# A change to a kernel

A Trainium2 kernel in raw Bass. Each change is traced through the code before it is run; then its result is given, and at the end why.

## The inputs

From the reference program:

~~~python
kernel_name = 'mk_flamingo_gated_d4_seqx_r8_027d01'
~~~

The reference program's inputs, by name, type and shape:

~~~text
x: float32 [32, 128, 128]
ctx_1024: float32 [32, 77, 128]
g_xattn: float32 [4]
g_ffn: float32 [4]
L0_xattn_Wq: float32 [128, 128]
L0_xattn_bq: float32 [128]
L0_xattn_Wk: float32 [128, 128]
L0_xattn_bk: float32 [128]
L0_xattn_Wv: float32 [128, 128]
L0_xattn_bv: float32 [128]
L0_xattn_Wo: float32 [128, 128]
L0_xattn_bo: float32 [128]
L0_ffn_router_w: float32 [8, 128]
L0_ffn_w1: float32 [8, 128, 512]
L0_ffn_w2: float32 [8, 512, 128]
L1_xattn_sim_alpha: float32 [1]
L1_xattn_sim_beta: float32 [1]
L1_ffn_router_w: float32 [8, 128]
L1_ffn_router_b: float32 [8]
L1_ffn_w1: float32 [8, 128, 512]
L1_ffn_b1: float32 [8, 512]
L1_ffn_w2: float32 [8, 512, 128]
L1_ffn_b2: float32 [8, 128]
L1_ffn_gamma: float32 [128]
L1_ffn_beta: float32 [128]
L2_xattn_Wq: float32 [128, 128]
L2_xattn_Wk: float32 [128, 128]
L2_xattn_Wv: float32 [128, 128]
L2_xattn_Wo: float32 [128, 128]
L2_ffn_m1: float32 [128, 64]
L2_ffn_m2: float32 [64, 8, 64]
L2_ffn_mb: float32 [8, 64]
L2_ffn_w1: float32 [128, 8, 64]
L2_ffn_w2: float32 [64, 8, 128]
L2_ffn_b2: float32 [128]
L3_xattn_gamma_media: float32 [128]
L3_xattn_beta_media: float32 [128]
L3_xattn_gamma_lat: float32 [128]
L3_xattn_beta_lat: float32 [128]
L3_xattn_Wq: float32 [128, 1024]
L3_xattn_bq: float32 [1024]
L3_xattn_Wkv: float32 [128, 2048]
L3_xattn_bkv: float32 [2048]
L3_xattn_Wo: float32 [1024, 128]
L3_xattn_bo: float32 [128]
L3_ffn_Wg: float32 [128, 8]
L3_ffn_Ws1: float32 [128, 256]
L3_ffn_Ws3: float32 [128, 256]
L3_ffn_Ws2: float32 [256, 128]
L3_ffn_We1: float32 [8, 128, 256]
L3_ffn_We3: float32 [8, 128, 256]
L3_ffn_We2: float32 [8, 256, 128]
~~~

## The kernel

This version passes the check below. Parts that the changes do not touch are left out, as marked.

~~~python
from contextlib import ExitStack
import concourse.bass as bass
from concourse import mybir
ALU = mybir.AluOpType
ACT = mybir.ActivationFunctionType
AX = mybir.AxisListType
F32 = mybir.dt.float32
BF16 = mybir.dt.bfloat16
F32R = mybir.dt.float32r
B = 32
S = 128
D = 128
KC = 77
HEADS = 16
DK = D // HEADS
HG = 4
NG = HEADS // HG
GB = 4
NGB = B // GB
GT = GB * S
# ... lines 21 to 26 left out
VPAD = D // HG + DK
# ... lines 28 to 37 left out
def wait(eng, sem, value):
    if isinstance(value, int) and value <= 0:
        return
    eng.wait_ge(sem, value)
# ... lines 42 to 70 left out
def allocate(nc, ctx):
    def sb(name, shape, dtype=F32):
        return ctx.enter_context(nc.sbuf_tensor(name, shape, dtype))
# ... lines 74 to 82 left out
    m.rstd = sb("x_rstd", [S, B])
    m.shift = sb("x_shift", [S, B])
# ... lines 85 to 89 left out
    m.ident = sb("identity", [128, 128])
    m.ident_bf = sb("identity_bf16", [128, 128], BF16)
    m.group_mask = sb("head_in_group_mask", [128, HG])
    m.gate = sb("tanh_gates", [128, 8])
    m.down = sb("descending_count", [128, 128])
    m.earlier = sb("earlier_rows", [128, 128], BF16)
# ... lines 96 to 105 left out
    m.psum = ctx.enter_context(nc.psum_tensor("psum", [128, 8, 512], F32))
# ... lines 107 to 109 left out
    m.bias_columns = sb("L0_bias_columns", [D, 3])
# ... lines 111 to 145 left out
def prepare(nc, ctx, m, a):
    def sem(name):
        return ctx.enter_context(nc.semaphore(name))
# ... lines 149 to 162 left out
    with nc.Block() as block:
# ... lines 164 to 174 left out
        def _(act):
# ... lines 176 to 185 left out
            act.dma_start(m.bias_columns[:, 0:1], column_of(a["L0_xattn_bq"])).then_inc(small_loaded, 16)
            act.dma_start(m.bias_columns[:, 1:2], column_of(a["L0_xattn_bk"])).then_inc(small_loaded, 16)
            act.dma_start(m.bias_columns[:, 2:3], column_of(a["L0_xattn_bv"])).then_inc(small_loaded, 16)
# ... lines 189 to 196 left out
            for u, w in enumerate((m.wq2, m.wk2, m.wv2, m.wo2)):
                nc.scalar.copy(w[:, :], m.psum[:, 0, u * D:(u + 1) * D]).then_inc(tr_read, 1)
            nc.scalar.copy(m.router_t[:, :], m.psum[:, 1, 0:E0]).then_inc(tr_read, 1)
            preload(nc, m, ACT.Sqrt)
        @block.gpsimd
        def _(pool):
            nc.gpsimd.memset(m.ident[:, :], 0.0).then_inc(blank, 1)
# ... lines 204 to 218 left out
            nc.gpsimd.affine_select(out=m.ident[:, :], in_=m.ident[:, :], compare_op=ALU.not_equal, fill=1.0,
                                    base=0, pattern=[[-1, 128]], channel_multiplier=1).then_inc(ident_ready, 1)
        @block.tensor
        def _(pe):
            pe.wait_ge(ident_ready, 1)
            for t in range(NT):
                pe.wait_ge(ctx_loaded[t * LOADS_X // NT], 16)
                for u in range(GB):
                    last = nc.tensor.transpose(m.psum[:, t % 8, u * KC:(u + 1) * KC], m.ctx[:, t * GB + u, :],
                                               m.ident[0:KC, 0:KC])
                last.then_inc(tr_done, 1)
            pe.wait_ge(w_loaded, 16 * 5)
            pe.wait_ge(tr_read, NT)
            for u in range(4):
                last = nc.tensor.transpose(m.psum[:, 0, u * D:(u + 1) * D], m.w2_raw[:, u, :], m.ident[:, :])
            last.then_inc(tr_done, 1)
            nc.tensor.transpose(m.psum[:, 1, 0:E0], m.router_raw[:, :], m.ident[0:E0, 0:E0]).then_inc(tr_done, 1)
        @block.vector
        def _(dve):
            dve.wait_ge(ident_ready, 1)
            nc.vector.tensor_copy(m.ident_bf[:, :], m.ident[:, :]).then_inc(identb_ready, 1)
            nc.vector.tensor_reduce(m.group_mask[:, :], m.ident[:, :].rearrange("p (j h d) -> p h j d", h=HG, d=DK),
# ... lines 241 to 250 left out
def preload(nc, m, func):
    column = next(m.unused_columns)
    nc.scalar.activation(m.unused[:, column:column + 1], m.one[:, 0:1], func)
# ... lines 254 to 266 left out
def rstd_of_x(nc, m, dve, sd_ready, rstd_ready, shift_ready, lo=0, hi=B, before=0, second=False):
    dve.wait_ge(sd_ready, before + 1)
    if second:
        rstd, shift, mean2, sd = m.rstd2[:, lo:hi], m.shift2[:, lo:hi], m.mean2_2[:, lo:hi], m.sd2[:, lo:hi]
    else:
        rstd, shift, mean2, sd = m.rstd[:, lo:hi], m.shift[:, lo:hi], m.mean2[:, lo:hi], m.sd[:, lo:hi]
    nc.vector.reciprocal(rstd, sd).then_inc(rstd_ready, 1)
    dve.wait_ge(rstd_ready, before + 1)
    nc.vector.scalar_tensor_tensor(shift, mean2, -0.5, rstd, ALU.mult, ALU.mult).then_inc(shift_ready, 1)
    dve.wait_ge(shift_ready, before + 1)
def head_attention(nc, m, sem, layer, w, r, clear):
    over_heads = layer == 2
    wq, wk, wv, wo = w
    n_rec = KC if over_heads else HEADS
    names = ("sd_ready rstd_ready shift_ready xn_ready xt_in_psum xt_ready proj_in_psum q_ready k_ready "
             "parts_ready var_ready scores_done negmax_ready shifted exp_ready sum_ready recip_ready probs_ready pt_in_psum "
             "ct_ready half_sums v_in_psum ot_in_psum ot_ready v_ready y_done x_done bias_added zeroed "
             "pt_read_0 pt_read_1 pt_read_2 pt_read_3 "
             "route_moments route_parts route_var route_sd route_rstd route_shift route_xn route_xt_in_psum route_xts route_logits route_logits_read "
             "route_exp_wanted route_exp route_link route_picked route_counted route_counts_read route_ranked route_known")
    s = {n: sem(f"{n}_{layer}") for n in names.split()}
    pt_read = [s[f"pt_read_{g}"] for g in range(NG)]
    gate = m.gate[:, layer:layer + 1]
    routes = r is not None
    EARLY = HBATCH - GB
    ROUTE, LATE = EARLY + 2, HBATCH + 2
    TRANSPOSE_STEPS = (ROUTE + 2, ROUTE + 3, ROUTE + 4, LATE + 1)
    LOGITS_STEPS = tuple(t + 2 for t in TRANSPOSE_STEPS)
    EXP = LOGITS_STEPS[-1]
    PICK, COUNT = EXP + 1, EXP + 3
    SCATTER = COUNT + 1
    PER_STEP = 3
    NORMALISE_STEPS = (ROUTE + 1, ROUTE + 2, ROUTE + 3, LATE + 1)
    looped = EARLY if routes else B - 2
    with ExitStack() as ctx:
        def sb(name, shape, dtype=F32):
            return ctx.enter_context(nc.sbuf_tensor(f"{name}_{layer}", shape, dtype))
        xn = sb("xn", [S, 2, D])
        xt = sb("xt", [D, 2, S])
        qt = sb("qt", [D, 2, S])
        ktm = sb("kt_masked", [D, 2, HG, KC])
        vpad = sb("v_padded", [KC, 2, HEADS, VPAD])
        e = sb("exp_scores", [S, 2, HEADS, KC])
        negmax = sb("negated_max", [S, 2, n_rec], BF16)
        total = sb("softmax_sum", [S, 2, n_rec])
        recip = sb("softmax_recip", [S, 2, n_rec])
        pt = sb("probs_transposed", [KC, HEADS, S])
        ot = sb("heads_out", [D, S])
        cts = sb("context_slot", [D, 2, KC])
        partial = sb("head_sums", [S, 14, KC]) if over_heads else None
        def scores_view():
            t = m.psum[:, 0:NG, 0:HG * KC]
            return t.rearrange("p j (h k) -> p k j h", k=KC) if over_heads else t.rearrange("p j (h k) -> p j h k", k=KC)
        def ahead(b, front):
            return front and not (isinstance(b, int) and b + 2 >= B)
        def per_row(t, par):
            return t[:, par, :] if over_heads else t[:, par, :].rearrange("p (j h) -> p j h", h=HG)
        with nc.Block() as block:
            if routes:
# ... lines 326 to 337 left out
            def _(pool):
                clear(pool)
                nc.gpsimd.memset(vpad[:, :, :, :], 0.0).then_inc(s["zeroed"], 1)
                def step(b, par, front, middle, back, tail):
                    if ahead(b, front):
                        wait(pool, s["v_in_psum"], b + 1)
                        nc.gpsimd.tensor_copy(cts[:, par, :], m.ctx_t[:, bass.ds((b + 2) * KC, KC)]).then_inc(s["ct_ready"], 1)
                    if front and layer == 0:
                        wait(pool, s["xn_ready"], b + 2)
                        nc.gpsimd.tensor_tensor(m.x[:, b + 1, :], m.x[:, b + 1, :], m.row_bo0[:, :],
                                                ALU.add).then_inc(s["bias_added"], 1)
                    if routes and isinstance(b, int) and b >= SCATTER:
# ... lines 350 to 352 left out
                        for pair in range((b - SCATTER) * PER_STEP, 2 * HBATCH if b == B + 1 else (b - SCATTER + 1) * PER_STEP):
                            nc.gpsimd.indirect_dma_start(m.sorted_x[0][:, :], bass.IndirectOffsetOnAxis(r.slot[:, 0, pair % 2, pair // 2:pair // 2 + 1], 0),
                                                         r.xn[:, pair // 2, :], None).then_inc(m.scattered[layer][0], 16)
                    if middle:
                        wait(pool, s["recip_ready"], b + 1)
                        for g in range(NG):
                            heads = slice(g * HG, (g + 1) * HG)
                            rec = recip[:, par, :].unsqueeze(1) if over_heads else recip[:, par, heads].unsqueeze(2)
                            nc.gpsimd.tensor_tensor(e[:, par, heads, :], e[:, par, heads, :], rec.to_broadcast([S, HG, KC]),
# ... lines 362 to 365 left out
            def _(act):
                act.wait_ge(s["var_ready"], 1)
                nc.scalar.activation(m.sd[:, :], m.var[:, :], ACT.Sqrt, bias=m.eps[:, 0:1]).then_inc(s["sd_ready"], 1)
                preload(nc, m, ACT.Exp)
                def copy_group(b, g):
                    wait(act, s["pt_in_psum"], (b - 1) * NG + g + 1)
                    wait(act, s["ot_in_psum"], b - 1)
                    nc.scalar.copy(pt[:, g * HG:(g + 1) * HG, :],
                                   m.psum[0:KC, 4 + g % 2, :].rearrange("p (h s) -> p h s", s=S)).then_inc(pt_read[g], 1)
# ... lines 375 to 380 stand in the diff
                        if layer == 0:
                            nc.scalar.activation(ot[:, :], m.psum[:, 7, 0:S], ACT.Identity,
# ... lines 383 to 407 stand in the diff
                        if layer == 0:
                            nc.scalar.activation(qt[:, nxt, :], m.psum[:, 6, S:2 * S], ACT.Identity,
# ... lines 410 to 423 stand in the diff
                        act.wait_ge(s["route_var"], 1 if at == ROUTE else 2)
                        nc.scalar.activation(m.sd2[:, lo:hi], m.var2[:, lo:hi], ACT.Sqrt, bias=m.eps[:, 0:1]).then_inc(s["route_sd"], 1)
                    if at == EXP:
                        act.wait_ge(s["route_exp_wanted"], 1)
                        nc.scalar.activation(r.probs[:, 0, :, :], r.probs[:, 0, :, :], ACT.Exp).then_inc(s["route_exp"], 1)
                pipeline4(act, step, looped=looped)
                preload(nc, m, ACT.Sqrt)
            @block.vector
            def _(dve):
# ... lines 433 to 436 left out
                    count_links[0] += 1
                    ins.then_inc(s["route_link"], 1)
                    dve.wait_ge(s["route_link"], count_links[0])
                def step(b, par, front, middle, back, tail):
                    nxt = 1 - par
                    at = b if routes and isinstance(b, int) else None
                    if middle:
                        wait(dve, s["scores_done"], b + 1)
# ... lines 445 to 450 stand in the diff
                            wait(dve, s["bias_added"], b - 1)
                        nc.vector.scalar_tensor_tensor(m.x[:, b - 2, :], m.psum[:, 7, S:2 * S], gate, m.x[:, b - 2, :],
                                                       ALU.mult, ALU.add).then_inc(s["x_done"], 1)
                    if at == EXP:
                        dve.wait_ge(s["route_logits"], PGROUPS)
                        raw = m.psum[:, 7, 256:256 + HBATCH * E0].rearrange("p (b e) -> p b e", e=E0)
                        link(nc.vector.tensor_reduce(r.top[:, 0, :], raw, AX.X, ALU.max))
                        nc.vector.tensor_tensor(r.probs[:, 0, :, :], raw, r.top[:, 0, :].unsqueeze(2).to_broadcast([S, HBATCH, E0]),
                                                ALU.subtract).then_inc(s["route_exp_wanted"], 1)
                    if at in (ROUTE, LATE):
                        lo, hi = (0, EARLY) if at == ROUTE else (EARLY, HBATCH)
                        dve.wait_ge(s["route_moments"], 1 if at == ROUTE else 2)
                        variance_of_x(nc, m, dve, s["route_parts"], s["route_var"], lo, hi, 0 if at == ROUTE else 1, True)
                    if at in (ROUTE + 1, LATE + 1):
                        lo, hi = (0, EARLY) if at == ROUTE + 1 else (EARLY, HBATCH)
                        rstd_of_x(nc, m, dve, s["route_sd"], s["route_rstd"], s["route_shift"], lo, hi, 0 if lo == 0 else 1, True)
                    if at in NORMALISE_STEPS:
                        g = NORMALISE_STEPS.index(at)
                        for n in range(g * GB, (g + 1) * GB):
                            ins = nc.vector.tensor_scalar(r.xn[:, n, :], m.x[:, n, :], m.rstd2[:, n:n + 1], m.shift2[:, n:n + 1], ALU.mult, ALU.add)
                        ins.then_inc(s["route_xn"], 1)
# ... lines 472 to 476 left out
                    if at == COUNT:
                        dve.wait_ge(s["route_counted"], 1)
                        nc.vector.tensor_copy(r.before[:, :, :], m.psum[:, 7, 256:256 + HBATCH * E0].rearrange("p (b e) -> p e b", e=E0)).then_inc(s["route_counts_read"], 1)
                        nc.vector.tensor_copy(r.total[:, :, :], m.psum[:, 7, 256 + HBATCH * E0:256 + 2 * HBATCH * E0].rearrange("p (b e) -> p e b", e=E0))\
                            .then_inc(s["route_counts_read"], 1)
                        dve.wait_ge(s["route_counts_read"], 2)
                        rank_pairs(nc, m, r, link)
                    if at == COUNT + 1:
                        slots_of_pairs(nc, m, r, 0, link, s["route_ranked"])
                    if at == COUNT + 2:
# ... lines 487 to 507 stand in the diff
                            wait(dve, s["sum_ready"], b)
                            nc.vector.tensor_tensor(partial[:, 0:8, :], e[:, par, 0:8, :], e[:, par, 8:16, :], ALU.add).then_inc(s["half_sums"], 1)
                            wait(dve, s["half_sums"], b * 3 + 1)
                            nc.vector.tensor_tensor(partial[:, 8:12, :], partial[:, 0:4, :], partial[:, 4:8, :], ALU.add).then_inc(s["half_sums"], 1)
                            wait(dve, s["half_sums"], b * 3 + 2)
                            nc.vector.tensor_tensor(partial[:, 12:14, :], partial[:, 8:10, :], partial[:, 10:12, :], ALU.add).then_inc(s["half_sums"], 1)
                            wait(dve, s["half_sums"], b * 3 + 3)
                            nc.vector.tensor_tensor(total[:, par, :], partial[:, 12, :], partial[:, 13, :], ALU.add).then_inc(s["sum_ready"], 1)
# ... lines 516 to 518 left out
                        wait(dve, s["probs_ready"], (b - 1) * NG)
                        nc.vector.reciprocal(recip[:, par, :], total[:, par, :]).then_inc(s["recip_ready"], 1)
                    if tail:
                        wait(dve, s["x_done"], b - 1)
                        moved = nc.vector.bn_stats(m.moments[:, b - 2, :], m.x[:, b - 2, :])
                        if at in (ROUTE - 1, LATE - 1):
                            moved.then_inc(s["route_moments"], 1)
                nc.vector.tensor_scalar(xn[:, 0, :], m.x[:, 0, :], m.rstd[:, 0:1], m.shift[:, 0:1], ALU.mult, ALU.add).then_inc(s["xn_ready"], 1)
                pipeline4(dve, step, looped=looped)
            @block.tensor
            def _(pe):
                def transposes(b, nxt, g):
                    if g >= 2:
# ... lines 532 to 539 stand in the diff
                    last.then_inc(s["pt_in_psum"], 1)
                def projections(b, par, nxt, front, middle):
                    if front:
                        wait(pe, s["xt_ready"], b + 2)
                    if middle:
                        wait(pe, s["ct_ready"], b + 1)
                        if not front:
                            wait(pe, s["k_ready"], b + 1)
                            wait(pe, s["v_ready"], b)
                        nc.tensor.matmul(m.psum[0:KC, 6, 3 * S:4 * S], cts[:, par, :], wv[:, :], start=True, stop=True).then_inc(s["v_in_psum"], 1)
                    if front:
                        nc.tensor.matmul(m.psum[:, 6, S:2 * S], wq[:, :], xt[:, nxt, :], start=True, stop=True)
                        wait(pe, s["ct_ready"], b + 2)
                        nc.tensor.matmul(m.psum[:, 6, 2 * S:2 * S + KC], wk[:, :], cts[:, nxt, :], start=True, stop=True)\
                            .then_inc(s["proj_in_psum"], 1)
# ... lines 555 to 560 stand in the diff
                        wait(pe, s["exp_ready"], b)
                        for j in range(NG):
                            rows = slice(32 * j, 32 * j + 32)
# ... lines 564 to 575 stand in the diff
                            g = LOGITS_STEPS.index(at)
                            pe.wait_ge(s["route_xts"], g + 1)
                            for t in range(GB):
                                mm = nc.tensor.matmul(m.psum[:, 7, 256 + (g * GB + t) * E0:256 + (g * GB + t + 1) * E0],
                                                      r.xts[:, g % 2 * GT + t * S:g % 2 * GT + (t + 1) * S], m.router_t[:, :], start=True, stop=True)
                            mm.then_inc(s["route_logits"], 1)
                        if at == COUNT:
                            pe.wait_ge(s["route_picked"], 1)
                            nc.tensor.matmul(m.psum[:, 7, 256:256 + HBATCH * E0], m.earlier[:, :], r.either[:, 0, :], start=True, stop=True)
# ... lines 585 to 632 stand in the diff
        def sb(name, shape, dtype=F32):
            return ctx.enter_context(nc.sbuf_tensor(f"{name}_ffn{layer}", shape, dtype))
        self.layer, self.packed = layer, packed
        self.w = sb("expert_weights_down", [128, E0, F0 // 128 * D]) if layer == 0 else None
        self.xn = sb("xn", [S, B, D])
        self.xts = sb("xt", [D, B * S if layer == 3 else 2 * GT])
        self.probs = sb("probs", [S, HALVES, HBATCH, E0])
        self.work, self.rec = sb("work", [S, HBATCH]), sb("weight_recip", [S, HBATCH])
        self.top = sb("top_probs", [S, 2, HBATCH])
# ... lines 642 to 644 left out
        self.before = sb("before_in_batch", [S, E0, HBATCH])
# ... lines 646 to 649 left out
        self.last = sb("expert_tiles_upto", [S, E0])
# ... lines 651 to 659 left out
def pick_first(nc, m, r, half, link):
    p, wide = r.probs[:, half, :, :], [S, HBATCH, E0]
    def spread(t):
        return t.unsqueeze(2).to_broadcast(wide)
# ... lines 664 to 671 left out
def pick_one(nc, m, r, half, k, link):
    p, wide, pk = r.probs[:, half, :, :], [S, HBATCH, E0], r.pick[:, k, :, :]
    def spread(t):
        return t.unsqueeze(2).to_broadcast(wide)
    down = m.down[:, 0:E0].unsqueeze(1).to_broadcast(wide)
# ... lines 677 to 689 left out
def weigh_experts(nc, m, r, half, link):
# ... lines 691 to 694 left out
    link(nc.vector.tensor_tensor(r.weight[:, half, :, :], r.top[:, :, :], r.rec[:, :].unsqueeze(1).to_broadcast([S, 2, HBATCH]), ALU.mult))
# ... lines 696 to 698 left out
def rank_pairs(nc, m, r, link):
# ... lines 700 to 705 left out
    link(nc.vector.tensor_tensor_scan(r.last[:, :], m.ones8[:, :], r.count[:, :], 0.0, ALU.mult, ALU.add))
    link(nc.vector.tensor_tensor(r.first[:, :], r.last[:, :], r.count[:, :], ALU.subtract))
    link(nc.vector.tensor_tensor(r.upto[:, :, :], r.upto[:, :, :], r.total[:, :, :], ALU.subtract))
    link(nc.vector.scalar_tensor_tensor(r.rank[:, :, :], r.first[:, :].unsqueeze(2).to_broadcast(by_expert), float(SUB), r.upto[:, :, :],
# ... lines 710 to 716 left out
def expert_of_tiles(nc, m, r, half, link, known):
    link(nc.vector.tensor_tensor(r.passed[:, :, :], m.tile_number[:, :].unsqueeze(2).to_broadcast([1, SUBS, E0]),
# ... lines 719 to 721 left out
def sparse_experts(nc, m, sem, layer, r, router_t, shared_weights, clear, out=None, tail=True):
# ... lines 723 to 742 left out
    with ExitStack() as ctx:
        def sb(name, shape, dtype=F32):
            return ctx.enter_context(nc.sbuf_tensor(f"{name}_ffn{layer}", shape, dtype))
        xn, xts, probs, top, either, slot, weight, expert = r.xn, r.xts, r.probs, r.top, r.either, r.slot, r.weight, r.expert
# ... lines 747 to 760 left out
        WANT, PICK, COUNT = 2, 3, 6
# ... lines 762 to 764 left out
        with nc.Block() as block:
            @block.sync
            def _(sync):
# ... lines 768 to 772 left out
                def load_weights(n):
# ... lines 774 to 778 left out
                    for u in range(TILE // SUB):
                        e = sync.value_load(expert[0:1, half, j * 2 + u:j * 2 + u + 1], min_val=0, max_val=E0 - 1)
                        sync.dma_start(w[:, k, u, :], r.packed[bass.ds(e, 1), :, 0:down_at].rearrange("o p c -> p (o c)")).then_inc(tile_loaded[k], 16)
# ... lines 782 to 808 left out
            def _(pool):
                clear(pool)
                for half in range(PLACED, HALVES):
                    pool.wait_ge(s["ranked"], half + 1 - PLACED)
                    for b in range(HBATCH):
                        for k in range(2):
                            nc.gpsimd.indirect_dma_start(m.sorted_x[half][:, :], bass.IndirectOffsetOnAxis(slot[:, half, k, b:b + 1], 0),
                                                         xn[:, half * HBATCH + b, :], None).then_inc(scattered[half], 16)
                for half in range(HALVES):
# ... lines 818 to 820 left out
                    for b in range(HBATCH if tail or half < HALVES - 1 else 0):
# ... lines 822 to 824 left out
                        for k in range(2):
                            nc.gpsimd.indirect_dma_start(yg[:, n % 4, k, :], None, m.sorted_y[half][:, :],
                                                         bass.IndirectOffsetOnAxis(slot[:, half, k, b:b + 1], 0)).then_inc(gathered[n % 4], 16)
            @block.scalar
            def _(act):
                act.wait_ge(s["var_ready"], 1)
                nc.scalar.activation(m.sd[:, :], m.var[:, :], ACT.Sqrt, bias=m.eps[:, 0:1]).then_inc(s["sd_ready"], 1)
                def copy_group(g):
                    act.wait_ge(s["xt_in_psum"], g + 1)
                    if g >= 2 and not shared:
                        act.wait_ge(s["logits_in_psum"], g - 1)
                    at = FIRST_GROUP + g if shared else g % 2
                    nc.scalar.copy(xts[:, at * GT:(at + 1) * GT], m.psum[:, 4 + (g if g < 2 else 3 - g), :]).then_inc(s["xts_ready"], 1)
# ... lines 838 to 842 left out
                for n in range(NTILES):
# ... lines 844 to 863 left out
                    if n == PICK:
                        act.wait_ge(s["exp_wanted"], 1)
                        nc.scalar.activation(probs[:, LAST, :, :], probs[:, LAST, :, :], ACT.Exp,
                                             scale=1.0 if layer == 0 else -1.0).then_inc(s["exp_ready"], 1)
# ... lines 868 to 879 left out
            def _(dve):
# ... lines 881 to 885 left out
                def normalise(g):
# ... lines 887 to 889 left out
                    ins.then_inc(s["xn_ready"], 1)
                def route_last(n):
                    p = probs[:, LAST, :, :]
                    raw = logits_at.rearrange("p (b e) -> p b e", e=E0)
                    if n == WANT:
                        dve.wait_ge(s["logits_in_psum"], PGROUPS)
                        if layer == 0:
                            link(nc.vector.tensor_reduce(top[:, 0, :], raw, AX.X, ALU.max))
                            nc.vector.tensor_tensor(p, raw, top[:, 0, :].unsqueeze(2).to_broadcast([S, HBATCH, E0]), ALU.subtract).then_inc(s["exp_wanted"], 1)
                        else:
                            nc.vector.tensor_copy(p, raw).then_inc(s["exp_wanted"], 1)
                    if n == PICK:
                        dve.wait_ge(s["exp_ready"], 1)
# ... lines 903 to 987 left out
            def _(pe):
                def group(g):
                    pe.wait_ge(s["xn_ready"], g + 1)
# ... lines 991 to 997 left out
                    mm.then_inc(s["xt_in_psum"], 1)
# ... lines 999 to 1009 left out
                def transposes(n):
                    pe.wait_ge(tile_loaded[n % DEPTH], 16 * LOADS * (n // DEPTH + 1))
                    if n >= 2:
                        pe.wait_ge(s["sorted_t_ready"], n - 1)
                    for u in range(TILE // 128):
                        mm = nc.tensor.transpose(m.psum[:, 6 + n % 2, u * 128:(u + 1) * 128], xs[:, n % DEPTH, u, :], m.ident[:, :])
                    mm.then_inc(s["sorted_t_in_psum"], 1)
# ... lines 1017 to 1114 left out
def competitive_attention(nc, m, sem, r, clear):
# ... lines 1116 to 1128 left out
    with ExitStack() as ctx:
        def sb(name, shape, dtype=F32):
            return ctx.enter_context(nc.sbuf_tensor(f"{name}_xattn1", shape, dtype))
        xn = sb("xn", [S, 2, GB, D])
        xt = sb("xt", [D, 2, GT])
# ... lines 1134 to 1143 left out
        with nc.Block() as block:
            @block.gpsimd
            def _(pool):
# ... lines 1147 to 1149 left out
                def gather(g):
                    for i in late_of(g):
                        n = B - HBATCH + i
                        wait(pool, s["late_combined"], i - 3)
                        for k in range(2):
                            nc.gpsimd.indirect_dma_start(r.gathered[:, n % 4, k, :], None, m.sorted_y[HALVES - 1][:, :],
                                                         bass.IndirectOffsetOnAxis(r.slot[:, HALVES - 1, k, i:i + 1], 0)).then_inc(m.gathered[0][n % 4], 16)
# ... lines 1157 to 1174 left out
            def _(act):
# ... lines 1176 to 1181 left out
                def step(g, par, front, middle, back):
# ... lines 1183 to 1189 left out
                    if front:
                        wait(act, s["xt_in_psum"], g)
# ... lines 1192 to 1196 left out
                        ins.then_inc(s["xn_ready"], 1)
                    if back:
                        wait(act, s["simt_in_psum"], g)
                        wait(act, s["y_done"], g - 1)
                        nc.scalar.copy(simt[:, :], m.psum[0:KC, 2, :]).then_inc(s["simt_ready"], 1)
                    if front:
                        wait(act, s["xt_in_psum"], g + 2)
                        wait(act, s["z_in_psum"], g)
                        nc.scalar.copy(xt[:, nxt, :], m.psum[:, 0, :]).then_inc(s["xt_ready"], 1)
                    if front:
# ... lines 1207 to 1209 left out
                        nc.scalar.activation(sv, m.psum[:, 1, 0:GB * KC], ACT.Exp,
                                             scale=minus_alpha_beta[:, 0:1], bias=minus_alpha_beta[:, 1:2]).then_inc(s["exp_ready"], 1)
                        wait(act, s["exp_ready"], g + 2)
# ... lines 1213 to 1216 left out
            def _(dve):
# ... lines 1218 to 1239 left out
                def step(g, par, front, middle, back):
# ... lines 1241 to 1250 left out
                    if back:
# ... lines 1252 to 1254 left out
                        nc.vector.tensor_scalar(tally[:, :, :].unsqueeze(3), agg[:, :, :, D:D + 1], 1.0, None, ALU.add).then_inc(s["back_link"], 1)
# ... lines 1256 to 1263 left out
                    if middle:
# ... lines 1265 to 1272 left out
                        nc.vector.tensor_tensor(pv, pv, code[:, :].unsqueeze(2).to_broadcast(wide), ALU.is_equal).then_inc(s["pick_ready"], 1)
                    if back:
# ... lines 1275 to 1277 left out
                        nc.vector.scalar_tensor_tensor(xg, m.psum[:, 5, :], gate, xg, ALU.mult, ALU.add).then_inc(s["x_done"], 1)
                        wait(dve, s["x_done"], g)
# ... lines 1280 to 1289 left out
            def _(pe):
                def step(g, par, front, middle, back):
# ... lines 1292 to 1304 left out
                    if front:
                        wait(pe, s["xn_ready"], g + 2)
                        wait(pe, s["xt_ready"], g + 1)
                        for t in range(GB):
                            mm = nc.tensor.transpose(m.psum[:, 0, t * S:(t + 1) * S], xn[:, nxt, t, :], m.ident[:, :])
                        mm.then_inc(s["xt_in_psum"], 1)
                    if front:
                        wait(pe, s["xt_ready"], g + 2)
                        wait(pe, s["exp_ready"], g + 1)
# ... lines 1314 to 1317 left out
                    if back:
                        wait(pe, s["back_link"], g * BACK)
                        wait(pe, s["simt_ready"], g)
                        wait(pe, s["x_done"], g - 1)
# ... lines 1322 to 1326 left out
def dense_feed_forward(nc, m, sem, clear):
# ... lines 1328 to 1332 left out
    with ExitStack() as ctx:
        def sb(name, shape, dtype=F32):
            return ctx.enter_context(nc.sbuf_tensor(f"{name}_ffn1", shape, dtype))
        xn = sb("xn", [S, 2, GB, D])
        xt = sb("xt", [D, 2, GT])
# ... lines 1338 to 1342 left out
        mean2, halves, var, sd, rstd, shift = (sb(n, [S, GB]) for n in ("z_mean2", "z_halves", "z_var", "z_sd", "z_rstd", "z_shift"))
        with nc.Block() as block:
            @block.gpsimd
            def _(pool):
                clear(pool)
                pool.wait_ge(s["rows_ready"], 2)
                def step(g, par, front, middle, back, tail):
                    nxt = 1 - par
                    wide = [S, GB, D]
                    if front:
                        wait(pool, s["xn_ready"], g + 2)
# ... lines 1354 to 1357 left out
                        nc.gpsimd.tensor_tensor(xv, xv, row_beta[:, :].unsqueeze(1).to_broadcast(wide), ALU.add).then_inc(s["moved"], 1)
                    if back:
                        zv, xv = z[:, nxt, :, :], m.x[:, bass.ds((g - 1) * GB, GB), :]
                        wait(pool, s["zn_ready"], g)
                        nc.gpsimd.tensor_tensor(zv, zv, row_gamma[:, :].unsqueeze(1).to_broadcast(wide), ALU.mult).then_inc(s["scaled"], 1)
                        wait(pool, s["scaled"], g)
                        wait(pool, s["moved"], g)
                        nc.gpsimd.tensor_tensor(xv, xv, zv, ALU.add).then_inc(s["x_done"], 1)
                pipeline4(pool, step, NGB)
            @block.scalar
            def _(act):
# ... lines 1369 to 1371 left out
                def step(g, par, front, middle, back, tail):
# ... lines 1373 to 1378 left out
                    if front:
                        wait(act, s["xt_in_psum"], g + 2)
                        nc.scalar.copy(xt[:, nxt, :], m.psum[:, 5, :]).then_inc(s["xt_ready"], 1)
# ... lines 1382 to 1387 left out
            def _(dve):
# ... lines 1389 to 1394 left out
                def step(g, par, front, middle, back, tail):
                    nxt = 1 - par
                    if front:
                        wait(dve, s["xt_in_psum"], g)
# ... lines 1399 to 1403 left out
                        ins.then_inc(s["xn_ready"], 1)
                    if back:
# ... lines 1406 to 1408 left out
                        wait(dve, s["x_done"], g - 2)
# ... lines 1410 to 1432 left out
                    if tail:
                        wait(dve, s["x_done"], g - 1)
# ... lines 1435 to 1438 left out
            def _(pe):
                pe.wait_ge(m.later_loaded, m.later_count)
                def step(g, par, front, middle, back, tail):
                    nxt = 1 - par
                    if middle:
                        wait(pe, s["xt_ready"], g + 1)
# ... lines 1445 to 1456 left out
                    if front:
                        wait(pe, s["xn_ready"], g + 2)
                        wait(pe, s["xt_ready"], g + 1)
                        for t in range(GB):
                            mm = nc.tensor.transpose(m.psum[:, 5, t * S:(t + 1) * S], xn[:, nxt, t, :], m.ident[:, :])
                        mm.then_inc(s["xt_in_psum"], 1)
                pipeline4(pe, step, NGB)
def controller_feed_forward(nc, m, sem, clear):
# ... lines 1465 to 1471 left out
    with ExitStack() as ctx:
        def sb(name, shape, dtype=F32):
            return ctx.enter_context(nc.sbuf_tensor(f"{name}_ffn2", shape, dtype))
        xn = sb("xn", [S, 2, D])
        xt = sb("xt", [D, 2, S])
# ... lines 1477 to 1483 left out
        with nc.Block() as block:
            @block.gpsimd
            def _(pool):
# ... lines 1487 to 1490 left out
                def step(b, par, front, middle, back, tail):
                    if front:
                        wait(pool, s["xn_ready"], b + 2)
# ... lines 1494 to 1502 left out
            def _(act):
                act.wait_ge(s["var_ready"], 1)
                nc.scalar.activation(m.sd[:, :], m.var[:, :], ACT.Sqrt, bias=m.eps[:, 0:1]).then_inc(s["sd_ready"], 1)
                def step(b, par, front, middle, back, tail):
                    nxt = 1 - par
                    if front:
                        wait(act, s["xt_in_psum"], b + 2)
# ... lines 1510 to 1579 left out
                        nc.tensor.transpose(m.psum[:, 0, 0:S], xn[:, nxt, :], m.ident[:, :]).then_inc(s["xt_in_psum"], 1)
# ... lines 1581 to 1604 left out
def latent_attention(nc, m, sem, r, clear):
# ... lines 1606 to 1614 left out
    SCALE = D ** -0.5
    with ExitStack() as ctx:
        def sb(name, shape, dtype=F32):
            return ctx.enter_context(nc.sbuf_tensor(f"{name}_xattn3", shape, dtype))
        wq, wkv, wo, b_rows, row_out, rows, c_moments = m.wq3, m.wkv3, m.wo3, m.b_rows3, m.row_out3, m.rows3, m.c_moments
        b_cols = sb("bias_columns", [D, 2, H3])
# ... lines 1621 to 1632 left out
        negmax = sb("negated_max", [S, 2, H3])
# ... lines 1634 to 1641 left out
        EARLY = HBATCH - GB
        ROUTE, LATE = EARLY + 1, HBATCH + 1
        TRANSPOSE_STEPS = (ROUTE + 2, ROUTE + 3, ROUTE + 4, LATE + 2)
# ... lines 1645 to 1650 left out
        with nc.Block() as block:
# ... lines 1652 to 1682 left out
            def _(act):
# ... lines 1684 to 1697 left out
                def step(b, par, front, middle, back):
# ... lines 1699 to 1707 left out
                    if isinstance(b, int) and b == RANK:
                        act.wait_ge(s["route_logits"], PGROUPS)
                        nc.scalar.activation(r.probs[:, 0, :, :], m.psum[:, 7, 384:384 + HBATCH * E0].rearrange("p (b e) -> p b e", e=E0), ACT.Exp,
                                             scale=-1.0).then_inc(s["route_exp"], 1)
# ... lines 1712 to 1717 left out
                    if middle:
                        wait(act, s["pt_in_psum"], (b - 1) * 4)
                        wait(act, s["recip_ready"], b - 1)
                        for h in range(H3):
                            if h % HH == 0:
                                wait(act, s["shift_bias_ready"], b * 2 + h // HH + 1)
                            ins = nc.scalar.activation(e[:, par, h, :], m.psum[:, h // HB, (h % HB) * KV:(h % HB + 1) * KV], ACT.Exp,
                                                       scale=SCALE, bias=shift_bias[:, par, h:h + 1], accum_out=total[:, par, h:h + 1])
# ... lines 1726 to 1810 left out
                        nc.vector.tensor_copy(r.before[:, :, :], m.psum[:, 5, 0:HBATCH * E0].rearrange("p (b e) -> p e b", e=E0)).then_inc(s["route_counts_read"], 1)
# ... lines 1812 to 1858 left out
            def _(pe):
# ... lines 1860 to 1886 left out
                def route_logits(g):
# ... lines 1888 to 2033 left out
~~~

## The check

Each version is built for the chip and then run in the instruction-level simulator with its race detector on. The run must end, and the outputs must be finite and agree with the reference within bounds. A version can fail by a data race, a semaphore race, a deadlock, NaN or inf, wrong values, a read of memory that it has not written, or a refusal by the build. The simulator fills memory that was never written with NaN and refuses most reads of bytes that still belong to an earlier tile.

## Change 1, to the kernel above

~~~diff
--- before.py
+++ after.py
@@ -375,6 +375,12 @@
                 def step(b, par, front, middle, back, tail):
                     nxt = 1 - par
                     at = b if routes and isinstance(b, int) else None
+                    if front:
+                        wait(act, s["xt_in_psum"], b + 2)
+                        wait(act, s["proj_in_psum"], b)
+                        nc.scalar.copy(xt[:, nxt, :], m.psum[:, 6, 0:S]).then_inc(s["xt_ready"], 1)
+                    if at is not None and at - 1 in (ROUTE, LATE):
+                        preload(nc, m, ACT.Exp)
                     if tail:
                         wait(act, s["ot_in_psum"], b - 1)
                         wait(act, s["y_done"], b - 2)
@@ -383,25 +389,13 @@
                                                  bias=m.bias_columns[:, 2:3]).then_inc(s["ot_ready"], 1)
                         else:
                             nc.scalar.copy(ot[:, :], m.psum[:, 7, 0:S]).then_inc(s["ot_ready"], 1)
-                    if at is not None and at - 1 in TRANSPOSE_STEPS:
-                        g = TRANSPOSE_STEPS.index(at - 1)
-                        act.wait_ge(s["route_xt_in_psum"], g + 1)
-                        wait(act, s["route_logits"], g - 1)
-                        nc.scalar.copy(r.xts[:, g % 2 * GT:(g % 2 + 1) * GT], m.psum[:, 4, :]).then_inc(s["route_xts"], 1)
-                    if front:
-                        wait(act, s["xt_in_psum"], b + 2)
-                        wait(act, s["proj_in_psum"], b)
-                        nc.scalar.copy(xt[:, nxt, :], m.psum[:, 6, 0:S]).then_inc(s["xt_ready"], 1)
-                    if at is not None and at - 1 in (ROUTE, LATE):
-                        preload(nc, m, ACT.Exp)
-                    if back:
-                        copy_group(b, 0)
-                        copy_group(b, 1)
-                    if middle:
-                        wait(act, s["shifted"], b + 1)
-                        wait(act, s["pt_in_psum"], (b - 1) * NG)
-                        nc.scalar.activation(e[:, par, :, :].rearrange("p (j h) k -> p j (h k)", h=HG),
-                                             m.psum[:, 0:NG, 0:HG * KC], ACT.Exp, scale=DK ** -0.5).then_inc(s["exp_ready"], 1)
+                    if middle:
+                        if isinstance(b, int) and b == 0:
+                            act.wait_ge(s["zeroed"], 1)
+                        wait(act, s["v_in_psum"], b + 1)
+                        wait(act, s["ot_in_psum"], b - 1)
+                        nc.scalar.copy(vpad[:, par, :, 0:DK], m.psum[0:KC, 6, 3 * S:4 * S].rearrange("p (h d) -> p h d", d=DK))\
+                            .then_inc(s["v_ready"], 1)
                     if front:
                         wait(act, s["proj_in_psum"], b + 2)
                         wait(act, s["scores_done"], b)
@@ -410,14 +404,20 @@
                                                  bias=m.bias_columns[:, 0:1]).then_inc(s["q_ready"], 1)
                         else:
                             nc.scalar.copy(qt[:, nxt, :], m.psum[:, 6, S:2 * S]).then_inc(s["q_ready"], 1)
-                    if middle:
-                        if isinstance(b, int) and b == 0:
-                            act.wait_ge(s["zeroed"], 1)
-                        wait(act, s["v_in_psum"], b + 1)
-                        wait(act, s["ot_in_psum"], b - 1)
-                        nc.scalar.copy(vpad[:, par, :, 0:DK], m.psum[0:KC, 6, 3 * S:4 * S].rearrange("p (h d) -> p h d", d=DK))\
-                            .then_inc(s["v_ready"], 1)
-                    if back:
+                    if back:
+                        copy_group(b, 0)
+                    if at in TRANSPOSE_STEPS:
+                        g = TRANSPOSE_STEPS.index(at)
+                        act.wait_ge(s["route_xt_in_psum"], g + 1)
+                        wait(act, s["route_logits"], g - 1)
+                        nc.scalar.copy(r.xts[:, g % 2 * GT:(g % 2 + 1) * GT], m.psum[:, 5, :]).then_inc(s["route_xts"], 1)
+                    if middle:
+                        wait(act, s["shifted"], b + 1)
+                        wait(act, s["pt_in_psum"], (b - 1) * NG)
+                        nc.scalar.activation(e[:, par, :, :].rearrange("p (j h) k -> p j (h k)", h=HG),
+                                             m.psum[:, 0:NG, 0:HG * KC], ACT.Exp, scale=DK ** -0.5).then_inc(s["exp_ready"], 1)
+                    if back:
+                        copy_group(b, 2)
                         copy_group(b, 3)
                     if at in (ROUTE, LATE):
                         lo, hi = (0, EARLY) if at == ROUTE else (EARLY, HBATCH)
@@ -445,6 +445,21 @@
                         wait(dve, s["shifted"], b - 1)
                         nc.vector.tensor_reduce(per_row(negmax, par), scores_view(), AX.XY if over_heads else AX.X,
                                                 ALU.max, negate=True).then_inc(s["negmax_ready"], 1)
+                    if front:
+                        wait(dve, s["proj_in_psum"], b + 2)
+                        wait(dve, s["scores_done"], b)
+                        kin = m.psum[:, 6, 2 * S:2 * S + KC].unsqueeze(1).to_broadcast([D, HG, KC])
+                        mask = m.group_mask[:, :].unsqueeze(2).to_broadcast([D, HG, KC])
+                        nc.vector.scalar_tensor_tensor(ktm[:, nxt, :, :], kin, m.bias_columns[:, 1:2] if layer == 0 else 0.0,
+                                                       mask, ALU.add, ALU.mult).then_inc(s["k_ready"], 1)
+                    if ahead(b, front):
+                        wait(dve, s["xt_in_psum"], b + 1)
+                        nc.vector.tensor_scalar(xn[:, par, :], m.x[:, b + 2, :], m.rstd[:, bass.ds(b + 2, 1)],
+                                                m.shift[:, bass.ds(b + 2, 1)], ALU.mult, ALU.add).then_inc(s["xn_ready"], 1)
+                    if back:
+                        wait(dve, s["pt_in_psum"], (b - 1) * NG + 2)
+                        wait(dve, s["ot_in_psum"], b - 1)
+                        nc.vector.tensor_copy(pt[:, HG:2 * HG, :], m.psum[0:KC, 5, :].rearrange("p (h s) -> p h s", s=S)).then_inc(pt_read[1], 1)
                     if tail:
                         wait(dve, s["y_done"], b - 1)
                         if layer == 0:
@@ -487,21 +502,6 @@
                         weigh_experts(nc, m, r, 0, link)
                     if at == COUNT + 3:
                         expert_of_tiles(nc, m, r, 0, link, s["route_known"])
-                    if back:
-                        wait(dve, s["pt_in_psum"], (b - 1) * NG + 3)
-                        wait(dve, s["ot_in_psum"], b - 1)
-                        nc.vector.tensor_copy(pt[:, 2 * HG:3 * HG, :], m.psum[0:KC, 4, :].rearrange("p (h s) -> p h s", s=S)).then_inc(pt_read[2], 1)
-                    if front:
-                        wait(dve, s["q_ready"], b + 2)
-                        wait(dve, s["v_ready"], b + 1)
-                        kin = m.psum[:, 6, 2 * S:2 * S + KC].unsqueeze(1).to_broadcast([D, HG, KC])
-                        mask = m.group_mask[:, :].unsqueeze(2).to_broadcast([D, HG, KC])
-                        nc.vector.scalar_tensor_tensor(ktm[:, nxt, :, :], kin, m.bias_columns[:, 1:2] if layer == 0 else 0.0,
-                                                       mask, ALU.add, ALU.mult).then_inc(s["k_ready"], 1)
-                    if ahead(b, front):
-                        wait(dve, s["xt_in_psum"], b + 1)
-                        nc.vector.tensor_scalar(xn[:, par, :], m.x[:, b + 2, :], m.rstd[:, bass.ds(b + 2, 1)],
-                                                m.shift[:, bass.ds(b + 2, 1)], ALU.mult, ALU.add).then_inc(s["xn_ready"], 1)
                     if middle:
                         wait(dve, s["exp_ready"], b + 1)
                         if over_heads:
@@ -532,8 +532,8 @@
                         wait(pe, pt_read[g - 2], b)
                     else:
                         wait(pe, pt_read[g + 2], b - 1)
-                    if g == 0 and routes and isinstance(b, int) and b - 1 in TRANSPOSE_STEPS:
-                        pe.wait_ge(s["route_xts"], TRANSPOSE_STEPS.index(b - 1) + 1)
+                    if g == 1 and routes and isinstance(b, int) and b in TRANSPOSE_STEPS:
+                        pe.wait_ge(s["route_xts"], TRANSPOSE_STEPS.index(b) + 1)
                     wait(pe, s["probs_ready"], (b - 1) * NG + g + 1)
                     for h in range(HG):
                         last = nc.tensor.transpose(m.psum[0:KC, 4 + g % 2, h * S:(h + 1) * S], e[:, nxt, g * HG + h, :], m.ident[:, :])
@@ -555,6 +555,12 @@
                 def step(b, par, front, middle, back, tail):
                     nxt = 1 - par
                     at = b if routes and isinstance(b, int) else None
+                    if front:
+                        wait(pe, s["xn_ready"], b + 2)
+                        wait(pe, s["q_ready"], b + 1)
+                        wait(pe, s["k_ready"], b + 1)
+                        wait(pe, s["v_ready"], b)
+                        nc.tensor.transpose(m.psum[:, 6, 0:S], xn[:, nxt, :], m.ident[:, :]).then_inc(s["xt_in_psum"], 1)
                     if middle:
                         wait(pe, s["q_ready"], b + 1)
                         wait(pe, s["k_ready"], b + 1)
@@ -564,12 +570,42 @@
                             last = nc.tensor.matmul(m.psum[:, j, 0:HG * KC], qt[rows, par, :],
                                                     ktm[rows, par, :, :].rearrange("p h k -> p (h k)"), start=True, stop=True)
                         last.then_inc(s["scores_done"], 1)
-                    if front:
-                        wait(pe, s["xn_ready"], b + 2)
-                        wait(pe, s["q_ready"], b + 1)
-                        wait(pe, s["k_ready"], b + 1)
-                        wait(pe, s["v_ready"], b)
-                        nc.tensor.transpose(m.psum[:, 6, 0:S], xn[:, nxt, :], m.ident[:, :]).then_inc(s["xt_in_psum"], 1)
+                    if tail:
+                        wait(pe, s["v_ready"], b - 1)
+                        wait(pe, s["x_done"], b - 2)
+                        wait(pe, s["ot_ready"], b - 2)
+                        if at is not None and at - 1 == EXP:
+                            pe.wait_ge(s["route_exp_wanted"], 1)
+                        if at is not None and at - 1 == COUNT:
+                            pe.wait_ge(s["route_counts_read"], 2)
+                        for g in range(NG):
+                            wait(pe, pt_read[g], b - 1)
+                        for h in range(HG):
+                            for g in range(NG):
+                                col = (g * HG + h) * VPAD - h * DK
+                                lhs = vpad[:, par, :, :].rearrange("p h c -> p (h c)")[:, col:col + 32]
+                                last = nc.tensor.matmul(m.psum[32 * g:32 * g + 32, 7, 0:S], lhs, pt[:, g * HG + h, :],
+                                                        start=(h == 0), stop=(h == HG - 1), skip_group_check=True)
+                        last.then_inc(s["ot_in_psum"], 1)
+                    if at in TRANSPOSE_STEPS:
+                        g = TRANSPOSE_STEPS.index(at)
+                        pe.wait_ge(s["route_xn"], g + 1)
+                        for t in range(GB):
+                            mm = nc.tensor.transpose(m.psum[:, 5, t * S:(t + 1) * S], r.xn[:, g * GB + t, :], m.ident[:, :])
+                        mm.then_inc(s["route_xt_in_psum"], 1)
+                    projections(b, par, nxt, front, middle)
+                    if back:
+                        transposes(b, nxt, 0)
+                    if middle:
+                        wait(pe, s["negmax_ready"], b + 1)
+                        for j in range(NG):
+                            nm = negmax[:, par, :]
+                            nm = nm.unsqueeze(1) if over_heads else nm[:, j * HG:(j + 1) * HG].unsqueeze(2)
+                            last = nc.tensor.matmul(m.psum[:, j, 0:HG * KC].rearrange("p (h k) -> p h k", k=KC), m.ident_bf[:, :],
+                                                    nm.to_broadcast([S, HG, KC]), start=False, stop=True, skip_group_check=True)
+                        last.then_inc(s["shifted"], 1)
+                    if back:
+                        transposes(b, nxt, 1)
                     if tail:
                         wait(pe, s["ot_ready"], b - 1)
                         if at in LOGITS_STEPS:
@@ -585,48 +621,9 @@
                             nc.tensor.matmul(m.psum[:, 7, 256 + HBATCH * E0:256 + 2 * HBATCH * E0], m.all_ones[:, :], r.either[:, 0, :], start=True, stop=True)\
                                 .then_inc(s["route_counted"], 1)
                         nc.tensor.matmul(m.psum[:, 7, S:2 * S], ot[:, :], wo[:, :], start=True, stop=True).then_inc(s["y_done"], 1)
-                    if over_heads:
-                        projections(b, par, nxt, front, middle)
-                    if back:
-                        transposes(b, nxt, 0)
-                        transposes(b, nxt, 1)
-                    if middle:
-                        wait(pe, s["negmax_ready"], b + 1)
-                        for j in range(NG):
-                            nm = negmax[:, par, :]
-                            nm = nm.unsqueeze(1) if over_heads else nm[:, j * HG:(j + 1) * HG].unsqueeze(2)
-                            last = nc.tensor.matmul(m.psum[:, j, 0:HG * KC].rearrange("p (h k) -> p h k", k=KC), m.ident_bf[:, :],
-                                                    nm.to_broadcast([S, HG, KC]), start=False, stop=True, skip_group_check=True)
-                        last.then_inc(s["shifted"], 1)
-                    if not over_heads:
-                        projections(b, par, nxt, front, middle)
                     if back:
                         transposes(b, nxt, 2)
                         transposes(b, nxt, 3)
-                        wait(pe, s["v_ready"], b)
-                        wait(pe, s["x_done"], b - 1)
-                        wait(pe, s["ot_ready"], b - 1)
-                        if at == EXP:
-                            pe.wait_ge(s["route_exp_wanted"], 1)
-                        if at == COUNT:
-                            pe.wait_ge(s["route_counts_read"], 2)
-                        for pair in ((0, 1), (2, 3)):
-                            for g in pair:
-                                wait(pe, pt_read[g], b)
-                            for h in range(HG):
-                                for g in pair:
-                                    col = (g * HG + h) * VPAD - h * DK
-                                    lhs = vpad[:, nxt, :, :].rearrange("p h c -> p (h c)")[:, col:col + 32]
-                                    last = nc.tensor.matmul(m.psum[32 * g:32 * g + 32, 7, 0:S], lhs, pt[:, g * HG + h, :],
-                                                            start=(h == 0), stop=(h == HG - 1), skip_group_check=True)
-                        last.then_inc(s["ot_in_psum"], 1)
-                    if at in TRANSPOSE_STEPS:
-                        g = TRANSPOSE_STEPS.index(at)
-                        pe.wait_ge(s["route_xn"], g + 1)
-                        wait(pe, pt_read[2], b)
-                        for t in range(GB):
-                            mm = nc.tensor.transpose(m.psum[:, 4, t * S:(t + 1) * S], r.xn[:, g * GB + t, :], m.ident[:, :])
-                        mm.then_inc(s["route_xt_in_psum"], 1)
                 pipeline4(pe, step, looped=looped)
 class Routing:
     def __init__(self, nc, ctx, layer, packed):
~~~

### Trace

1. Hunks in diff order.
   - ACT step: the xt copy (bank 6, 0:S) and the preload come first, then the ot copy. The router copy moves from step `at - 1 in TRANSPOSE_STEPS`, bank 4, to `at in TRANSPOSE_STEPS`, bank 5.
   - ACT step: the v copy now precedes the q copy (both bank 6). Group 0 and then the router copy precede the exp. ACT now takes groups 0, 2 and 3.
   - DVE: the ktm build, the next xn and the pt group move up. DVE takes group 1 (bank 5) instead of group 2 (bank 4). The ktm waits change from `q_ready b+2` and `v_ready b+1` to `proj_in_psum b+2` and `scores_done b`.
   - PE `transposes`: the router guard moves from g == 0 with b-1 to g == 1 with b.
   - PE step: the xt transpose is first. The PV matmuls move from back (item b-1, `nxt`) to tail (item b-2, `par`). The router transposes go to bank 5 before `projections`. The transposes are spread as 0, then 1, then (logits and y matmul), then 2, 3.

2. PV, moved to tail. Step b handles item b-2, whose parity is `par`, and `lhs = vpad[:, par, ...]` matches. v of item b-2 makes v_ready b-1, which `wait(pe, s["v_ready"], b - 1)` covers. The copies of pt for item b-2 happen in step b-1, the (b-1)th back step, and `wait(pe, pt_read[g], b - 1)` covers all four groups. At b=2 each wait is for 1; at b=33 each is for 32.

3. Can pt or vpad be overwritten before PV reads it? The next pt copies are in step b, in `copy_group` and the DVE group 1 copy, and both wait `ot_in_psum >= b-1`, the count after PV of item b-2. The vpad[par] copy in step b waits for the same value. These bytes are ordered.

4. Buffers qt, ktm, xt and e. qt[nxt] was last read by the scores of b-1, count b, and both writers wait `scores_done b`. xt[nxt] was read by the q matmul of b-1; `proj_in_psum b` covers it. e[par] was read by the transposes of b-2, and `pt_in_psum (b-1)*NG` covers it.

5. Bank 5 ownership. The router transposes write bank 5 in step b with no pt wait of their own. Group 1 (DVE) and group 3 (ACT) of step b-1 last read it, and the tail block just above waits `pt_read[g] >= b-1` for every g. Closed by that loop. Bank 4's group 0 waits `pt_read[2] >= b-1`.

6. Bank 7. PV waits `x_done b-2` and `ot_ready b-2`, so earlier readers are finished. The logits read at EXP is held off the next PV by `at - 1 == EXP` with `route_exp_wanted`; the counts read is held off by `at - 1 == COUNT` with `route_counts_read` 2. These match the later PV position.

7. Bank 6, the changed ACT and DVE orders. PE issues the v matmul with `.then_inc(s["v_in_psum"], 1)`, then the q and k matmuls into other columns of the same bank. ACT's v copy now waits `v_in_psum b+1` and `ot_in_psum b-1`, not `proj_in_psum b+2`. Before, the q copy with its `proj_in_psum b+2` wait came first. Nothing now separates the ACT read from the q or k write. DVE's ktm read also waits only for `proj_in_psum b+2` and `scores_done b`, while ACT may be reading v or q. The Trainium skill's PSUM page states that two engines on one bank and quadrant collide even at disjoint columns, and reads against reads too. This is a real unordered pair on hardware. The columns are disjoint, so no bytes conflict; whether the check flags it depends on its bank rule and on the timing.

8. Steady-state progress. Step b: PE's xt transpose needs xn_ready b+2, made in DVE step b-1. Scores need exp b from step b-1. PV needs x_done b-2 from step b-1. Then `projections` needs xt_ready b+2, which is ACT's first item. ACT's ot, v, q and group 0 follow PE's order; negmax needs only scores. Group 1 on DVE needs the transposes before y, and y needs ot_ready b-1, already issued on ACT. No cycle in an ordinary step.

9. Router steps. `TRANSPOSE_STEPS = (ROUTE + 2, ROUTE + 3, ROUTE + 4, LATE + 1)` and `LOGITS_STEPS = tuple(t + 2 ...)`, unchanged. The value of HBATCH is in left-out lines, but relative to ROUTE: g=0 transposes at R+2, g=1 at R+3, g=2 at R+4. Logits for g=0 are at R+4.
   - Step R+2, g=0: PE makes route_xt_in_psum 1. ACT's logits wait is for -1, skipped; the copy makes route_xts 1. PE's transposes(1) waits for route_xts 1: passes.
   - Step R+3, g=1: the logits wait is for 0, skipped by `value <= 0`. route_xts reaches 2, and PE passes.

10. Step R+4, g=2. Is the slot reuse wait still satisfiable at the new place? ACT reaches `act.wait_ge(s["route_xt_in_psum"], 3)`, which PE meets, then `wait(act, s["route_logits"], g - 1)`, a wait for 1. PE's queue in this step: router transposes, projections, transposes 0, negmax, then transposes(b, nxt, 1). There `g == 1 and routes and isinstance(b, int) and b in TRANSPOSE_STEPS` holds, so PE executes `pe.wait_ge(s["route_xts"], 3)`.

11. Who raises route_logits to 1? Only `mm.then_inc(s["route_logits"], 1)` under `at in LOGITS_STEPS`, first true at R+4, inside the tail block that follows transposes(1) in PE's program. At R+2 and R+3 it is not issued, so the count is 0. ACT waits for PE's later instruction, and PE waits for ACT's copy. PE's instructions are in order, so the logits cannot pass the wait.

12. Was the passing order free of this? There ACT's g=2 copy is in step R+5, and PE's matching wait is at g == 0 in step R+5, after the step R+4 logits. The move by one step took away that distance while the logits steps stayed put. R+4 is past the dynamic loop (`looped = EARLY`, ROUTE = EARLY + 2), so `at` is an integer and both branches exist. Calls with `r` set take them; router groups, `scattered[layer]` and `route_known` are printed for this function.

13. Weighing. The cycle of steps 10 and 11 holds on every schedule: ACT on route_logits >= 1, PE on route_xts >= 3. The bank 6 overlap of step 7 can come earlier in time, but it is a matter of timing and of how the detector treats disjoint columns. The certain fault ranks first: the forecast is that the run stops in the first routed head attention at ROUTE + 4, with a bank 6 conflict as the alternative.

Verdict before the run: it deadlocks (chance of passing: 3 in 100).

### Result

The version failed with a data race.

~~~text
PsumBankConflict: PSUM bank conflict (core 0): Activation READ(psum) and the earlier DVE READ(psum) both use PSUM bank 6, partitions 0-31, and nothing orders them: the earlier instruction is DVE instruction #48 and engine Activation is only synchronized with DVE instructions through #47.
Prior Instruction I-1336 : DVE TensorScalarPtr wait:S[proj_in_psum_0]>=1 out=[dt.float32@kt_masked_0_set:[[616, 128], [1, 308]]] in=[dt.float32@psum_set+3328:[[4096, 128], [0, 4], [1, 77]], dt.float32@L0_bias_columns_set+1:[[3, 128], [1, 1]], dt.float32@head_in_group_mask_set:[[4, 128], [1, 4], [0, 77]]] op0=AluOpType.add reverse0=False op1=AluOpType.mult reverse1=False apply_transpose=False is_tensor_scalar_addr=False is_scalar_tensor_tensor=True is_tensor_tensor_scan=False negate_second_output=False  update:S[k_ready_0]++1
Current Instruction I-654 : ACT Activation wait:S[proj_in_psum_0]>=1 out=[dt.float32@qt_0_set:[[256, 128], [1, 128]]] in=[dt.float32@psum_set+3200:[[4096, 128], [1, 128]], dt.float32@L0_bias_columns_set:[[3, 128], [1, 1]], 1, 0] func=ActivationFunctionType.Identity  update:S[q_ready_0]++1
~~~

## Trying a fix

Step 7 found it: DVE `kt_masked_0` and ACT `qt_0` both wait `proj_in_psum_0` >= 1 and read bank 6 unordered. The v copy needs `proj_in_psum` too. Steps 10 and 11 also hold, and at LATE + 1 PE waits `route_xn` 4 ahead of `projections`, a second deadlock.

~~~diff
--- before.py
+++ after.py
@@ -291,6 +291,6 @@
     EARLY = HBATCH - GB
     ROUTE, LATE = EARLY + 2, HBATCH + 2
-    TRANSPOSE_STEPS = (ROUTE + 2, ROUTE + 3, ROUTE + 4, LATE + 1)
-    LOGITS_STEPS = tuple(t + 2 for t in TRANSPOSE_STEPS)
+    TRANSPOSE_STEPS = (ROUTE + 3, ROUTE + 4, ROUTE + 5, LATE + 2)
+    LOGITS_STEPS = tuple(t + 1 for t in TRANSPOSE_STEPS)
     EXP = LOGITS_STEPS[-1]
     PICK, COUNT = EXP + 1, EXP + 3
@@ -395,4 +395,6 @@
                         wait(act, s["v_in_psum"], b + 1)
                         wait(act, s["ot_in_psum"], b - 1)
+                        if front:
+                            wait(act, s["proj_in_psum"], b + 2)
                         nc.scalar.copy(vpad[:, par, :, 0:DK], m.psum[0:KC, 6, 3 * S:4 * S].rearrange("p (h d) -> p h d", d=DK))\
                             .then_inc(s["v_ready"], 1)
@@ -447,6 +449,6 @@
                                                 ALU.max, negate=True).then_inc(s["negmax_ready"], 1)
                     if front:
-                        wait(dve, s["proj_in_psum"], b + 2)
-                        wait(dve, s["scores_done"], b)
+                        wait(dve, s["q_ready"], b + 2)
+                        wait(dve, s["v_ready"], b + 1)
                         kin = m.psum[:, 6, 2 * S:2 * S + KC].unsqueeze(1).to_broadcast([D, HG, KC])
                         mask = m.group_mask[:, :].unsqueeze(2).to_broadcast([D, HG, KC])
~~~

Bank 6 now passes from PE to ACT's v and q copies, then to DVE, then to the next transpose. Router transposes move one step later, after their `route_xn`; logits, EXP and COUNT keep their steps, so the third copy's `route_logits` 1 comes from the previous step. No wait points forward within a step in the printed lines. The risk is a left-out line at PICK, or another bank pair that the first stop hid. Chance of passing: 85 in 100.

The patched version passed the check.

The run confirms that no conflict, race or deadlock is left in the check; it was not run on a chip. The patch cures the bank 6 fault by order, but no run tested the `TRANSPOSE_STEPS` hunk alone. It gives up the overlap of DVE's `ktm` read with ACT's q and v reads, a v copy ahead of the q and k matmuls, and the router transposes at ROUTE + 2 to ROUTE + 4.

## Why change 1 failed

The deciding rule is bank exclusivity between engines, reads included, from the Trainium skill's PSUM page. Before the change, DVE's `q_ready b+2` and `v_ready b+1` held its read behind ACT's reads, and the q copy's `proj_in_psum b+2` wait, ahead of the v copy, kept both off PE's writes. A chip would likely be harmed: that page reports error 1004 and wrong data for overlapping reads. This kernel on a chip: not run.

The trace in hindsight. The forecast was wrong. Step 7 reached the pair ("while ACT may be reading v or q") but left it as "whether the check flags it depends on its bank rule and on the timing". Missing order is a property of the waits, not of timing, and the PSUM page it cited covers disjoint columns. Step 7 also never ran the first trip: at b = -1 both readers already wait for `proj_in_psum` 1.

Step 13 therefore ranked wrongly. It put a cycle at ROUTE + 4 ahead of a conflict that stands in the first front step. Step 1 had listed the replaced waits, and step 4 checked the new ones only for overwriting `ktm`, not for bank sharing.

The cycle of steps 10 and 11 follows from the code, but no run reached it. The trace missed a second one at LATE + 1: PE waits there for `route_xn` 4 ahead of `projections` and the y matmul, while DVE normalises that group only after its `proj_in_psum` and `y_done` waits. No run reached that one either. The patched version has neither: the first logits are at ROUTE + 4 and ACT's third copy at ROUTE + 5, and the last router transposes are at LATE + 2, after the normalising step.

To carry over. When a wait on another reader's completion is replaced by a wait on the common producer, check whether the two readers run on different engines and share a PSUM bank and quadrant, even at disjoint columns. Do it at the first trip, before ranking faults that come later in the program.
